# A change to a kernel

A Trainium2 kernel in Tile for eight cores. Each change is traced through the code before it is run; then its result is given, and at the end why.

## The inputs

From the reference program:

~~~python
kernel_name = 'mk_conv_attn_hybrid_d2_conv_nchw128_r2_43427f'
~~~

The reference program's inputs, by name, type and shape, before any split over the cores:

~~~text
x: bfloat16 [16, 64, 32, 32]
L0_conv_w_i2s: bfloat16 [128, 64]
L0_conv_w_left: bfloat16 [128, 32, 2]
L0_conv_b_left: bfloat16 [128]
L0_conv_w_right: bfloat16 [128, 32, 2]
L0_conv_b_right: bfloat16 [128]
L0_conv_w_skip: bfloat16 [64, 32]
L0_conv_b_skip: bfloat16 [64]
L1_attn_W_in: bfloat16 [64, 256]
L1_attn_W_delta: bfloat16 [128, 128]
L1_attn_W_B: bfloat16 [128, 128]
L1_attn_W_C: bfloat16 [128, 128]
L1_attn_W_out: bfloat16 [128, 64]
L1_attn_A: bfloat16 [128, 128]
L1_attn_D: bfloat16 [128]
L1_ffn_gate_w: bfloat16 [32, 64]
L1_ffn_gate_b: bfloat16 [32]
L1_ffn_weight1: bfloat16 [32, 65, 256]
L1_ffn_weight2: bfloat16 [32, 257, 64]
~~~

## The kernel

This version passes the check below. Parts that the changes do not touch are left out, as marked.

~~~python
from concourse import bass, mybir, masks
BF = mybir.dt.bfloat16
F32 = mybir.dt.float32
AF = mybir.ActivationFunctionType
OP = mybir.AluOpType
ENG = mybir.EngineType
_STOP = None
def input_shard_spec():
    return {"x": (("core_a", "core_b", "hbm"), None, None, None)}
def _lstm_weights(nc, ins, w, lw):
    t = {}
    t["wl"] = lw.tile([128, 32, 2], BF, name="wl")
    t["wr"] = lw.tile([128, 32, 2], BF, name="wr")
    t["wi"] = lw.tile([128, 64], BF, name="wi")
    t["ws"] = lw.tile([64, 32], BF, name="ws")
    t["brow"] = lw.tile([1, 4, 128], BF, name="brow")
    t["bsk16"] = lw.tile([128, 1], BF, name="bsk16")
    nc.sync.dma_start(out=t["wl"][:], in_=ins["L0_conv_w_left"][:, :, :])
    nc.scalar.dma_start(out=t["wr"][:], in_=ins["L0_conv_w_right"][:, :, :])
    nc.sync.dma_start(out=w["xT"][:], in_=ins["x"][:, :, :, :].rearrange("b c h w -> (b c) (h w)"))
    nc.scalar.dma_start(out=t["wi"][:], in_=ins["L0_conv_w_i2s"][:, :])
    for s in range(4):
# ... lines 23 to 29 left out
def _load_rest(nc, ins, w, sb, lw, ud):
    win = []
    for b in range(2):
        t = sb.tile([128, 256], BF, name=f"win{b}")
# ... lines 34 to 36 left out
    wcat = sb.tile([128, 3, 128], BF, name="wcat")
    nc.sync.dma_start(out=wcat[:, 0, :], in_=ins["L1_attn_W_B"][:, :])
    nc.sync.dma_start(out=wcat[:, 1, :], in_=ins["L1_attn_W_delta"][:, :])
    wc = sb.tile([128, 128], BF, name="wc")
    nc.sync.dma_start(out=wc[:], in_=ins["L1_attn_W_C"][:, :])
    A = sb.tile([128, 128], BF, name="A")
    nc.sync.dma_start(out=A[:], in_=ins["L1_attn_A"][:, :])
    gw = sb.tile([32, 64], BF, name="gw")
    nc.sync.dma_start(out=gw[:], in_=ins["L1_ffn_gate_w"][:, :])
    gb16 = sb.tile([64, 1], BF, name="gb16")
# ... lines 47 to 51 left out
    w2b = sb.tile([16, 2, 64], BF, name="w2b")
    nc.sync.dma_start(out=w2b[:], in_=ins["L1_ffn_weight2"][:, 256:257, :].rearrange("(p e) h o -> p e (h o)", e=2))
    bm = sb.tile([32, 2], BF, name="bm")
# ... lines 55 to 57 left out
    me16 = sb.tile([128, 64], BF, name="me16")
# ... lines 59 to 63 left out
    zero = lw.tile([128, 1056], BF, name="zero")
# ... lines 65 to 69 left out
    mean_w = sb.tile([128, 128], F32, name="mean_w")
# ... lines 71 to 73 left out
    mean16 = sb.tile([128, 128], BF, name="mean16")
    nc.gpsimd.tensor_copy(out=mean16[:], in_=mean_w[:])
    eps = sb.tile([128, 1], F32, name="eps")
    nc.gpsimd.memset(eps[:], 1e-5)
    nc.gpsimd.tensor_copy(out=wcat[:, 2, :], in_=w["ident"][:])
    mask = sb.tile([128, 32], BF, name="mask")
    for q in range(4):
        nc.gpsimd.tensor_copy(out=mask[q * 32:q * 32 + 32, :], in_=w["ident"][q * 32:q * 32 + 32, q * 32:q * 32 + 32])
    adg = sb.tile([128, 32, 128], BF, name="adg")
    nc.gpsimd.tensor_mul(adg[:], A[:].unsqueeze(1).to_broadcast([128, 32, 128]), mask[:].unsqueeze(2).to_broadcast([128, 32, 128]))
    onesq = sb.tile([128, 128], BF, name="onesq")
    nc.gpsimd.memset(onesq[:], 1.0)
    kqj = "p (q k j) -> p k q j"
    wz = []
    for b in range(2):
        t = sb.tile([128, 128], BF, name=f"wz{b}")
        nc.gpsimd.tensor_scalar(out=t[:].rearrange("p (k q j) -> p k q j", k=4, q=4), in0=win[b][:, 128:256].rearrange(kqj, k=4, q=4), scalar1=0.5, scalar2=None, op0=OP.mult)
        wz.append(t)
    gb = sb.tile([64, 1], F32, name="gb")
    nc.gpsimd.tensor_copy(out=gb[:], in_=gb16[:])
    gcat = sb.tile([32, 2, 64], BF, name="gcat")
    for b in range(2):
        nc.gpsimd.tensor_copy(out=gcat[:, b, :], in_=gw[:])
    gqs = [[sb.tile([128, 4, 128], BF, name=f"gq{i}{t}") for t in range(2)] for i in range(2)]
    mds = [sb.tile([128, 768], BF, name=f"md{i}") for i in range(3)]
    for t in gqs[0] + gqs[1] + mds:
        nc.gpsimd.memset(t[:], 0.0)
    w.update(bm=bm, me16=me16, mask=mask, mean16=mean16, win=win, wcat=wcat, wc=wc, mean=mean_w, eps=eps, adg=adg, onesq=onesq, wz=wz, gb=gb, gcat=gcat, w2b=w2b, gqs=gqs, mds=mds)
def _lstm(nc, tc, ins, w, sb, lw, lt, x1):
    xT = w["xT"]
    wl, wr, wi, ws, brow = lt["wl"], lt["wr"], lt["wi"], lt["ws"], lt["brow"]
    wt = [lw.tile([128, 4, 128], BF, name=f"wt{t}") for t in range(2)]
    whL = lw.tile([128, 4, 128], BF, name="whL")
    whR = lw.tile([128, 4, 128], BF, name="whR")
    skL = lw.tile([128, 128], BF, name="skL")
    skR = lw.tile([128, 128], BF, name="skR")
    dl = [lw.tile([128, 33, 34], BF, name=f"dl{i}") for i in range(2)]
    hb = [lw.tile([128, 33, 32], BF, name=f"hb{i}") for i in range(2)]
# ... lines 112 to 117 left out
    cat = lw.tile([128, 3, 128], BF, name="cat")
    cats = lw.tile([64, 4, 32], BF, name="cats")
    xm = lw.tile([128, 32, 32], BF, name="xm")
# ... lines 121 to 127 left out
    with tc.psum_pool(name="lp0", bufs=1) as lp0:
        p = lp0.tile([128, 128], BF, name="tph")
# ... lines 130 to 135 left out
        for tap in range(2):
            p = lp0.tile([128, 128], BF, name=f"tp{tap}")
            nc.tensor.transpose(p[:], cat[:, tap, :], w["ident"][:])
            for s in range(4):
                r = slice(s * 32, s * 32 + 32)
                nc.scalar.copy(wt[tap][r, :, r], p[r, :].rearrange("p (q f) -> p q f", q=4))
    cst = lw.tile([128, 32, 32], BF, name="cst")
    with tc.psum_pool(name="lp", bufs=1) as lp, tc.sbuf_pool(name="ls", bufs=3) as ls:
        pre = [lp.tile([128, 4, 256], F32, name=f"pre{k}") for k in range(4)]
        with tc.manual_schedule(engines={ENG.PE}):
            for k in range(4):
                cs = slice(k * 256, k * 256 + 256)
                for q in range(4):
                    nc.tensor.matmul(pre[k][:, q, :], whL[:, q, :], xT[:, cs], start=(q % 2 == 0), stop=True, skip_group_check=True)
                    nc.tensor.matmul(pre[k][:, q, :], whR[:, q, :], xm[:].rearrange("p h w -> p (h w)")[:, cs], start=False, stop=True, skip_group_check=True)
                for q in range(4):
                    nc.tensor.matmul(pre[k][:, q, :], brow[0:1, q, :], w["ones"][:, 0:256], start=False, stop=True, skip_group_check=True)
        for t in range(32):
            cur, prv = t % 2, (t + 1) % 2
            for k in range(4):
                rs = slice(k * 8, k * 8 + 8)
                rs1 = slice(k * 8 + 1, k * 8 + 9)
                sg = ls.tile([128, 4, 8, 32], BF, name="sg")
                nc.scalar.activation(sg[:].rearrange("p q h w -> p (q h w)"), pre[k][:].rearrange("p q n -> p (q n)"), AF.Sigmoid)
                cc = cst[:, rs, :]
                if t == 0:
                    nc.vector.tensor_mul(cc, sg[:, 2], sg[:, 3])
                else:
                    ig = ls.tile([128, 8, 32], BF, name="ig")
                    nc.vector.tensor_mul(ig[:], sg[:, 2], sg[:, 3])
                    nc.vector.tensor_mul(cc, cc, sg[:, 1])
                    nc.vector.tensor_add(cc, cc, ig[:])
                th = ls.tile([128, 8, 32], BF, name="th")
                nc.scalar.activation(th[:], cc, AF.Tanh)
                hn = hb[cur][:, rs1, :]
                nc.vector.tensor_mul(hn, sg[:, 0], th[:])
                if t < 31:
                    nc.vector.tensor_sub(dl[cur][:, rs1, 2:34], hn, hb[prv][:, rs1, :])
            for k in range(4):
                if t < 31:
                    for q in range(4):
                        o = pre[k][:, q, :].rearrange("p (h w) -> p h w", h=8)
                        nc.tensor.matmul(o, wt[0][:, q, :], dl[cur][:, k * 8:k * 8 + 8, 1:33], start=False, stop=True, skip_group_check=True)
                        nc.tensor.matmul(o, wt[1][:, q, :], dl[cur][:, k * 8 + 1:k * 8 + 9, 1:33], start=False, stop=True, skip_group_check=True)
            if t == 0:
                _load_rest(nc, ins, w, sb, lw, w["ud"])
                nc.gpsimd.tensor_copy(out=cats[:], in_=ws[:].unsqueeze(1).to_broadcast([64, 4, 32]))
                bsk = lw.tile([128, 1], F32, name="bsk")
                nc.gpsimd.tensor_copy(out=bsk[:], in_=lt["bsk16"][:])
                won = sb.tile([128, 64], BF, name="won")
                nc.sync.dma_start(out=won[:], in_=ins["L1_attn_W_out"][:, :])
                perm = sb.tile([128, 128], BF, name="perm")
                nc.gpsimd.tensor_copy(out=perm[:].rearrange("p (k q j) -> p k q j", k=4, q=4), in_=w["ident"][:].rearrange("p (q k j) -> p k q j", k=4, q=4))
                wo = sb.tile([128, 2, 128], BF, name="wo")
                nc.gpsimd.memset(wo[:], 0.0)
                gT = sb.tile([128, 64], F32, name="gT")
                nc.gpsimd.memset(gT[:], 0.0)
                w2bT = sb.tile([128, 16], F32, name="w2bT")
                woc = sb.tile([128, 2, 128], BF, name="woc")
                nc.gpsimd.memset(woc[:], 0.0)
                w.update(perm=perm, wo=wo, woc=woc, gT=gT, w2bT=w2bT)
    hf = hb[1]
    hrev = lw.tile([128, 32, 32], BF, name="hrev")
    with tc.psum_pool(name="lp2", bufs=1) as lp2:
        nc.scalar.activation(w["warm"][:], w["eps"][0:1, :], AF.Ln)
        p = lp2.tile([128, 64], BF, name="tps")
        nc.tensor.transpose(p[:], cats[:].rearrange("p s f -> p (s f)"), w["ident"][0:64, 0:64])
        for s in range(4):
            r = slice(s * 32, s * 32 + 32)
            c0 = (s % 2) * 64
            nc.scalar.copy((skL if s < 2 else skR)[r, c0:c0 + 64], p[r, :])
        for c in range(2):
            nc.vector.tensor_copy(out=hrev[:, c * 16:c * 16 + 16], in_=hf[:, c * 16:c * 16 + 16, ::-1])
            p = lp2.tile([128, 512], F32, name=f"sk{c}")
# ... lines 210 to 213 left out
        pw = lp2.tile([128, 64], F32, name="pw")
        nc.tensor.matmul(pw[:], w["perm"][:], won[:], start=True, stop=True)
        for b in range(2):
            nc.scalar.copy(w["wo"][:, b, b * 64:b * 64 + 64], pw[:])
        wm = lw.tile([128, 1], F32, name="wm")
        nc.vector.tensor_reduce(out=wm[:], in_=pw[:], axis=mybir.AxisListType.X, op=OP.add)
        nc.vector.tensor_scalar(out=wm[:], in0=wm[:], scalar1=-1.0 / 64, scalar2=None, op0=OP.mult)
        for b in range(2):
            nc.scalar.activation(w["woc"][:, b, b * 64:b * 64 + 64], pw[:], AF.Identity, bias=wm[:])
        p = lp2.tile([128, 32], BF, name="pgt")
        nc.tensor.transpose(p[:], w["gcat"][:].rearrange("p b c -> p (b c)"), w["ident"][0:32, 0:32])
        for b in range(2):
            nc.scalar.copy(w["gT"][b * 64:b * 64 + 64, :].rearrange("p (e b l) -> p e b l", e=2, b=2)[:, :, b, :], p[b * 64:b * 64 + 64, :].rearrange("p (l e) -> p e l", e=2))
        p = lp2.tile([128, 16], BF, name="pwb")
        nc.tensor.transpose(p[:], w["w2b"][:].rearrange("p e o -> p (e o)"), w["ident"][0:16, 0:16])
        nc.scalar.copy(w["w2bT"][:], p[:])
def _ssm(nc, tc, ins, w, x1, xn, finish):
    ud, wcat, wc, adg, perm, wo, mds, gqs = (w[n] for n in ("ud", "wcat", "wc", "adg", "perm", "wo", "mds", "gqs"))
    with tc.sbuf_pool(name="sw", bufs=1) as sw:
        xs = sw.tile([128, 2, 8, 2, 64], BF, name="xs")
        zs = sw.tile([128, 2, 2, 512], BF, name="zs")
        d3 = sw.tile([128, 3, 2, 512], BF, name="d3")
        CT = sw.tile([128, 2, 2, 512], BF, name="CT")
        D1 = sw.tile([128, 2, 2, 512], BF, name="D1")
        nc.gpsimd.memset(D1[:], 0.0)
        def front(lp, m0, m1, xs_pool_op):
            n = (m1 - m0) * 64
            cs = slice(m0 * 128, m1 * 128)
            ms = slice(m0, m1)
            hs = slice(m0 * 64, m1 * 64)
            pf = lp()
            for b in range(2):
                nc.tensor.matmul(pf[b][:, 0:2 * n], w["win"][b][:, 0:128], xn[:, cs], start=True, stop=True, skip_group_check=True)
                v = pf[b][:, 0:2 * n].rearrange("p (m l t) -> p t m l", m=m1 - m0, t=2)
                if b:
                    nc.vector.tensor_copy(out=xs[:, :, ms, b, :], in_=v)
                else:
                    nc.scalar.copy(xs[:, :, ms, b, :], v)
            pf = lp()
            for b in range(2):
                for t in range(2):
                    nc.tensor.matmul(pf[b][:, t * n:t * n + n], wcat[:, 1, :], xs[:, t, ms, b, :], start=True, stop=True, skip_group_check=True)
                v = pf[b][:, 0:2 * n].rearrange("p (t l) -> p t l", t=2)
                if b:
                    nc.vector.tensor_copy(out=d3[:, 0:2, b, hs], in_=v)
                else:
                    nc.scalar.copy(d3[:, 0:2, b, hs], v)
                xs_pool_op.tensor_add(d3[:, 2, b, hs], d3[:, 0, b, hs], d3[:, 1, b, hs])
        with tc.psum_pool(name="lnp", bufs=1) as lp, tc.psum_pool(name="sp0", bufs=2) as sp0, tc.sbuf_pool(name="sz", bufs=1) as sz:
            ce = sz.tile([128, 1024], F32, name="ce")
            sq = sz.tile([128, 1024], BF, name="sq")
            rs = sz.tile([128, 1024], F32, name="rs")
            pv = lp.tile([128, 1024], F32, name="pv")
            pm = lp.tile([128, 1024], F32, name="pm")
# ... lines 268 to 275 left out
            nc.scalar.activation(rs[:], rs[:], AF.Exp, scale=-0.5)
            nc.vector.tensor_mul(xn[:, 0:128], ce[:, 0:128], rs[:, 0:128])
            nc.vector.tensor_mul(xn[:, 128:512], ce[:, 128:512], rs[:, 128:512])
            nc.gpsimd.tensor_mul(xn[:, 512:1024], ce[:, 512:1024], rs[:, 512:1024])
            nc.sync.dma_start(out=w["ced"][:, :], in_=ce[:])
            def lpa():
                return [sp0.tile([128, 512], F32, name=f"pf{b}") for b in range(2)]
            front(lpa, 0, 1, nc.vector)
            front(lpa, 1, 4, nc.gpsimd)
        with tc.sbuf_pool(name="sA", bufs=6, reuse_waits="tile") as sA, tc.sbuf_pool(name="sB", bufs=5, reuse_waits="tile") as sB, \
             tc.sbuf_pool(name="sc", bufs=2, reuse_waits="tile") as sc, tc.sbuf_pool(name="sd", bufs=1, reuse_waits="tile") as sd, \
             tc.psum_pool(name="pa", bufs=2, reuse_waits="tile") as pa, tc.psum_pool(name="pb", bufs=3, reuse_waits="tile") as pb, \
             tc.psum_pool(name="py", bufs=1, reuse_waits="tile") as py:
            side, sideD = {}, {}
            def at(d, i, f):
                d.setdefault(i, []).append(f)
            def back(c, b, i0):
                cs = slice(c * 512, c * 512 + 512)
                ms = slice(c * 4, c * 4 + 4)
                hs = slice(c * 256, c * 256 + 256)
                h = {}
                def s0():
                    pg = pa.tile([128, 2, 256], F32, name="pg")
                    for t in range(2):
                        nc.tensor.matmul(pg[:, t], wc[:], xs[:, t, ms, b, :], start=True, stop=True, skip_group_check=True)
                    nc.scalar.copy(CT[:, b, :, hs], pg[:])
                def s1():
                    h["z"] = pa.tile([128, 512], F32, name="pg")
                    nc.tensor.matmul(h["z"][:], w["wz"][b][:], xn[:, cs], start=True, stop=True)
                    h["sg"] = sd.tile([128, 512], BF, name="sg")
                    nc.scalar.activation(h["sg"][:], h["z"][:], AF.Tanh)
                def s2():
                    v = "p (l t) -> p t l"
                    nc.vector.scalar_tensor_tensor(out=zs[:, b, :, hs], in0=h["sg"][:].rearrange(v, t=2), scalar=1.0, in1=h["z"][:].rearrange(v, t=2), op0=OP.add, op1=OP.mult)
                def s3():
                    h["p5"] = pa.tile([128, 4, 64], F32, name="pg")
                    nc.tensor.matmul(h["p5"][:], wcat[:, 0, :], xs[:, 0, ms, b, :], start=True, stop=True)
                def s4():
                    G = sd.tile([128, 4, 64], BF, name="G")
                    nc.vector.tensor_mul(G[:], xs[:, 0, ms, b, :], h["p5"][:])
                    h["CG"] = sd.tile([128, 256], BF, name="CG")
                    nc.gpsimd.tensor_mul(h["CG"][:], G[:].rearrange("p m l -> p (m l)"), CT[:, b, 0, hs])
                def s5():
                    h["p6"] = pa.tile([128, 256], F32, name="pg")
                    nc.tensor.matmul(h["p6"][:], w["onesq"][:], h["CG"][:], start=True, stop=True)
                def s6():
                    nc.vector.tensor_mul(D1[:, b, 0, hs], d3[:, 0, b, hs], h["p6"][:])
                at(side, i0, s0)
                at(side, i0 + 1, s1)
                at(sideD, i0 + 1, s2)
                at(side, i0 + 2, s3)
                at(sideD, i0 + 2, s4)
                at(side, i0 + 5, s5)
                at(sideD, i0 + 5, s6)
            def front2(i0):
                h = {}
                ms, hs = slice(4, 8), slice(256, 512)
                def f0(b):
                    pg = pa.tile([128, 512], F32, name="pg")
                    nc.tensor.matmul(pg[:], w["win"][b][:, 0:128], xn[:, 512:1024], start=True, stop=True)
                    nc.scalar.copy(xs[:, :, ms, b, :], pg[:].rearrange("p (m l t) -> p t m l", m=4, t=2))
                def f1(b):
                    pg = pa.tile([128, 2, 256], F32, name="pg")
                    for t in range(2):
                        nc.tensor.matmul(pg[:, t], wcat[:, 1, :], xs[:, t, ms, b, :], start=True, stop=True, skip_group_check=True)
                    nc.scalar.copy(d3[:, 0:2, b, hs], pg[:])
                    nc.gpsimd.tensor_add(d3[:, 2, b, hs], d3[:, 0, b, hs], d3[:, 1, b, hs])
                for b in range(2):
                    at(side, i0 + 2 * b, lambda b=b: f0(b))
                    at(side, i0 + 4 + 2 * b, lambda b=b: f1(b))
            back(0, 0, 1)
            back(0, 1, 7)
            front2(18)
            back(1, 0, 34)
            back(1, 1, 42)
            toks, Ss, P1s, yps = {}, {}, {}, {}
            aas, a12s, injs, pxs, b1s, m1s = {}, {}, {}, {}, {}, {}
            build = []
            def tok(m):
                res = []
                pt = pa.tile([128, 2, 512], F32, name="pg")
                for t in range(2):
                    nc.tensor.matmul(pt[:, t, 0:384], xs[:, t, m].rearrange("p b l -> p (b l)"), wcat[:].rearrange("p a n -> p (a n)"), start=True, stop=True, skip_group_check=True)
                tk = sc.tile([128, 2, 384], BF, name="tk")
                nc.scalar.copy(tk[:], pt[:, :, 0:384])
                for t in range(2):
                    U = sc.tile([128, 32, 128], BF, name=f"U{t}")
                    Gq = gqs[m % 2][t]
                    res.append((Gq, U))
                    if m:
                        db = ud[m % 2][t]
                        nc.sync.dma_start(out=db[:, :].rearrange("q (j s) -> q j s", j=32)[:, :, 0:128], in_=tk[:, t, 128:256])
                        for q in range(4):
                            nc.sync.dma_start(out=U[q * 32:q * 32 + 32], in_=db[q:q + 1, 0:131072].rearrange("a (j l d) -> (a j) l d", j=32, l=32))
                    for q in (0, 2, 1, 3):
                        r = slice(q * 32, q * 32 + 32)
                        eng = nc.gpsimd if m or q % 2 else nc.vector
                        eng.tensor_mul(Gq[r, q, :], tk[r, t, 0:128], tk[r, t, 256:384])
                def ubuild(k):
                    for t in range(2):
                        eng = nc.gpsimd if k else nc.vector
                        uv = res[t][1][:].rearrange("p l (q k j) -> p k l q j", q=4, k=4)[:, k]
                        dv = tk[:, t, 128:256].rearrange("p (q k j) -> p k q j", q=4, k=4)[:, k]
                        eng.tensor_mul(uv, dv.unsqueeze(1).to_broadcast([128, 32, 4, 8]), w["mask"][:].unsqueeze(2).unsqueeze(3).to_broadcast([128, 32, 4, 8]))
                if m == 0:
                    build.append(ubuild)
                toks[m] = res
            yorder = [(b, t, l) for t in (1, 0) for b in range(2) for l in range(32)]
            yq = []
            def ymm(wu, idx):
                b, t, l = yorder[idx]
                src = (P1s if t == 0 else Ss)[wu][:, b, :, l]
                nc.tensor.matmul(yps[wu][:, b, t, l:l + 1], src, CT[:, b, t, wu * 32 + l:wu * 32 + l + 1], start=False, stop=True, skip_group_check=True)
            def ynext():
                if yq:
                    ymm(*yq.pop(0))
            def yinit(wu):
                yp = py.tile([128, 2, 2, 32], F32, name="yp")
                yps[wu] = yp
                nc.tensor.matmul(yp[:], perm[:], D1[:, :, :, wu * 32:wu * 32 + 32], start=True, stop=True, skip_group_check=True)
            def yfin(wu):
                zv = zs[:, :, :, wu * 32:wu * 32 + 32]
                nc.vector.tensor_mul(zv, zv, yps[wu][:])
            def mdset(wu):
                cp = (lambda o, i: nc.vector.tensor_copy(out=o, in_=i)) if wu == 0 else (lambda o, i: nc.sync.dma_start(out=o, in_=i))
                md = mds[wu % 3]
                ps = slice(wu * 32, wu * 32 + 32)
                for q in range(4):
                    r = slice(q * 32, q * 32 + 32)
                    cp(md[r, q * 128:q * 128 + 128].rearrange("p (t b l) -> p t b l", t=2, b=2), d3[r, 0:2, :, ps])
                    o = md[r, 512 + (q // 2) * 128:640 + (q // 2) * 128].rearrange("p (b q l) -> p b q l", b=2, q=2)
                    cp(o[:, :, q % 2, :], d3[r, 2, :, ps])
            def evac(s):
                return s % 4 == 3
            def u_view(s, t):
                wu, g = s // 8, s % 8
                k, h = g // 2, g % 2
                G, U = toks[wu // 2][t]
                return G, U[:].rearrange("p l (q k j) -> p q k j l", q=4, k=4)[:, h * 2:h * 2 + 2, k]
            def arg(s, part):
                wu, g = s // 8, s % 8
                k, h = g // 2, g % 2
                md = mds[wu % 3]
                ops = []
                hold = {}
                def alloc():
                    hold["pg"] = pa.tile([128, 1024], F32, name="pg")
                    if part == 0:
                        aas[s] = sA.tile([128, 16, 2, 2, 32], BF, name="aa")
                    elif part == 2:
                        a12s[s] = sB.tile([128, 2, 16, 32], F32, name="a12")
                    elif part == 3:
                        b1s[s] = sd.tile([128, 2, 16, 32], BF, name="b1")
                def mm(j):
                    if j == 0:
                        alloc()
                    pg = hold["pg"]
                    if part < 2:
                        nc.tensor.matmul(pg[:, j * 256:j * 256 + 256], adg[:, k * 8 + part * 4 + j, :], md[:, h * 256:h * 256 + 256], start=True, stop=True, skip_group_check=True)
                    elif part == 2:
                        nc.tensor.matmul(pg[:, j * 128:j * 128 + 128], adg[:, k * 8 + j, :], md[:, 512 + h * 128:640 + h * 128], start=True, stop=True, skip_group_check=True)
                    else:
                        G, uv = u_view(s, 0)
                        nc.tensor.matmul(pg[:, j * 512:j * 512 + 512].rearrange("p (q j l) -> p q j l", q=2, j=8), G[:, j * 2 + wu % 2, :], uv, start=True, stop=True, skip_group_check=True)
                    ynext()
                    if j == n - 1:
                        if part < 2:
                            aav = aas[s][:].rearrange("p (q a j) t b l -> p a q j (t b l)", q=2, a=2)
                            nc.scalar.activation(aav[:, part], pg[:].rearrange("p (j q x) -> p q j x", j=4, q=2), AF.Exp)
                        elif part == 2:
                            nc.scalar.activation(a12s[s][:].rearrange("p b (q j) l -> p (b q) j l", q=2), pg[:].rearrange("p (j x l) -> p x j l", j=8, x=4), AF.Exp)
                        else:
                            nc.scalar.copy(b1s[s][:].rearrange("p b d l -> p (b d l)"), pg[:])
                n = (4, 4, 8, 2)[part]
                return [lambda j=j: mm(j) for j in range(n)]
            def run(ops):
                for o in ops:
                    o()
            def injms(s):
                wu, g = s // 8, s % 8
                if wu:
                    injs[s] = sB.tile([128, 2, 16], BF, name="inj")
                    nc.gpsimd.tensor_mul(injs[s][:], a12s[s][:, :, :, 0], Ss[wu - 1][:, :, g * 16:g * 16 + 16, 31])
                if s > 2:
                    nc.gpsimd.memset(a12s[s][:, :, :, 0:1], 0.0)
            def bx1(i):
                s, b = i // 2, i % 2
                if evac(s):
                    return
                G, uv = u_view(s, 0)
                pxs[i] = pb.tile([128, 16, 32], F32, name="px")
                nc.tensor.matmul(pxs[i][:].rearrange("p (q j) l -> p q j l", q=2), G[:, b * 2 + (s // 8) % 2, :], uv, start=True, stop=True, skip_group_check=True)
            def m1(i):
                s, b = i // 2, i % 2
                if not evac(s):
                    nc.vector.tensor_mul(pxs[i][:], aas[s][:, :, 1, b, :], pxs[i][:])
                elif b == 0:
                    m1s[s] = sd.tile([128, 2, 16, 32], BF, name="m1")
                    nc.vector.tensor_mul(m1s[s][:], aas[s][:, :, 1, :, :].rearrange("p d b l -> p b d l"), b1s[s][:])
            def bx2(i):
                s, b = i // 2, i % 2
                wu = s // 8
                if evac(s):
                    pxs[i] = pb.tile([128, 16, 32], F32, name="px")
                G, uv = u_view(s, 1)
                px = pxs[i]
                pv = px[:].rearrange("p (q j) l -> p q j l", q=2)
                if evac(s):
                    nc.tensor.matmul(pv, G[:, b * 2 + wu % 2, :], uv, start=True, stop=True, skip_group_check=True)
                    nc.tensor.matmul(px[:], w["ident"][:], m1s[s][:, b], start=False, stop=True, skip_group_check=True)
                else:
                    nc.tensor.matmul(pv, G[:, b * 2 + wu % 2, :], uv, start=False, stop=True, skip_group_check=True)
                if wu:
                    nc.tensor.matmul(px[:, :, 0], w["ident"][:], injs[s][:, b, :], start=False, stop=True, skip_group_check=True)
            def scan(i):
                s, b = i // 2, i % 2
                wu, g = s // 8, s % 8
                if s < 3 and b == 0:
                    nc.vector.memset(a12s[s][:, :, :, 0:1], 0.0)
                nc.vector.tensor_tensor_scan(Ss[wu][:, b, g * 16:g * 16 + 16, :].rearrange("p d l -> p (d l)"), a12s[s][:, b].rearrange("p d l -> p (d l)"), pxs[i][:].rearrange("p d l -> p (d l)"), 0.0, op0=OP.mult, op1=OP.add)
            def p1c(s):
                wu, g = s // 8, s % 8
                gs = slice(g * 16, g * 16 + 16)
                if g == 0:
                    P1s[wu] = sc.tile([128, 2, 128, 32], BF, name="P1")
                if wu:
                    a1 = aas[s][:, :, 0, :, :].rearrange("p d b l -> p b d l")
                    nc.gpsimd.tensor_mul(P1s[wu][:, :, gs, 0], a1[:, :, :, 0], Ss[wu - 1][:, :, gs, 31])
                else:
                    nc.gpsimd.memset(P1s[wu][:, :, gs, 0:1], 0.0)
            def p1(s):
                wu, g = s // 8, s % 8
                gs = slice(g * 16, g * 16 + 16)
                a1 = aas[s][:, :, 0, :, :].rearrange("p d b l -> p b d l")
                nc.gpsimd.tensor_mul(P1s[wu][:, :, gs, 1:32], a1[:, :, :, 1:32], Ss[wu][:, :, gs, 0:31])
            with tc.manual_schedule(engines={ENG.PE, ENG.DVE, ENG.Pool, ENG.Activation}):
# ... lines 512 to 522 left out
                for part in range(3):
                    run(arg(1, part))
                bx2(0)
                build[0](2)
                for part in range(3):
                    run(arg(2, part))
                build[0](3)
                for i in range(256):
                    s = i // 2
                    wu, g = s // 8, s % 8
                    if i % 16 == 0:
                        Ss[wu] = sc.tile([128, 2, 128, 32], BF, name="S")
                        if wu and wu < 15:
                            mdset(wu + 1)
                    if wu % 2 == 0 and i % 16 == 8 and wu < 14:
                        tok(wu // 2 + 1)
                    for f in side.get(i, ()):
                        f()
                    if i + 2 < 256:
                        bx1(i + 2)
                    if i + 1 < 256:
                        m1(i + 1)
                    if wu:
                        if i % 16 == 0:
                            yinit(wu - 1)
                        yq.extend((wu - 1, n) for n in range((i % 16) * 10, min(128, (i % 16) * 10 + 10)))
                    pre, post = [], []
                    if s + 3 < 128:
                        ev = arg(s + 3, 3) if evac(s + 3) else []
                        if i % 2 == 0:
                            A0, A1 = arg(s + 3, 0), arg(s + 3, 1)
                            if ev:
                                pre, post = A0, A1
                            else:
                                pre, post, rest = A0, A1[:2], A1[2:]
                                B = arg(s + 3, 2)
                            if ev:
                                rest, B = [], arg(s + 3, 2)
                        elif ev:
                            pre, post = B, ev
                        else:
                            pre, post = rest + B[:3], B[3:]
                    early = evac(s) and i % 2 == 0
                    if early:
                        bx2(i + 1)
                    run(pre)
                    if i + 1 < 256 and not early:
                        bx2(i + 1)
                    run(post)
                    while yq:
                        ynext()
                    scan(i)
                    for f in sideD.get(i, ()):
                        f()
                    if i % 16 == 13 and wu:
                        yfin(wu - 1)
                    if i % 2:
                        if s + 1 < 128:
                            p1c(s + 1)
                        if s + 3 < 128:
                            injms(s + 3)
# ... lines 584 to 588 left out
        with tc.sbuf_pool(name="late", bufs=1, reuse_waits="tile") as late:
            _moe(nc, tc, ins, w, x1, zs, late, finish)
def _moe(nc, tc, ins, w, x1, zs, mw, finish):
    wo, woc = w["wo"], w["woc"]
    ce1 = mw.tile([128, 1024], F32, name="ce1")
    nc.sync.dma_start(out=ce1[:], in_=w["ced"][:, :])
    w1 = mw.tile([65, 32, 256], BF, name="w1")
    nc.sync.dma_start(out=w1[:], in_=ins["L1_ffn_weight1"][:, :, :].rearrange("e d h -> d e h"))
    w2 = mw.tile([128, 2, 32, 64], BF, name="w2")
    for hh in range(2):
        nc.sync.dma_start(out=w2[:, hh], in_=ins["L1_ffn_weight2"][:, hh * 128:hh * 128 + 128, :].rearrange("e h o -> h e o"))
    ce = mw.tile([128, 1024], F32, name="ce2")
    t2 = mw.tile([128, 1024], F32, name="t2")
    sq = mw.tile([128, 1024], BF, name="sq2")
    cb = mw.tile([128, 1024], BF, name="cb2")
    lg = mw.tile([64, 1024], F32, name="lg")
    rs = mw.tile([64, 1024], F32, name="rs2")
    XT = mw.tile([128, 8, 128], BF, name="XT")
    WT = mw.tile([128, 8, 64], BF, name="WT")
    t16 = mw.tile([64, 16], F32, name="t16")
    p65 = mw.tile([65, 32, 2], BF, name="p65")
    nc.gpsimd.memset(p65[64:65], 1.0)
    mine = [mw.tile([128, 512], BF, name=f"mine{c}") for c in range(2)]
    halves = [slice(0, 512), slice(512, 1024)]
    with tc.psum_pool(name="mp0", bufs=1, reuse_waits="tile") as mp:
        v = "p (l t) -> p t l"
        pv = mp.tile([64, 1024], F32, name="pv2")
        plg = mp.tile([64, 1024], F32, name="plg")
        pc = [mp.tile([128, 2, 256], F32, name=f"pc{c}") for c in range(2)]
        po = [mp.tile([128, 2, 256], F32, name=f"po{c}") for c in range(2)]
        for c, cs in enumerate(halves):
            hs = slice(c * 256, c * 256 + 256)
            for b in range(2):
                nc.tensor.matmul(pc[c][:], woc[:, b, :], zs[:, b, :, hs], start=(b == 0), stop=(b == 1))
            nc.vector.tensor_add(ce[:, cs].rearrange(v, t=2), pc[c][:], ce1[:, cs].rearrange(v, t=2))
            nc.scalar.activation(sq[:, cs], ce[:, cs], AF.Square)
        for c, cs in enumerate(halves):
# ... lines 626 to 629 left out
        for c, cs in enumerate(halves):
            nc.tensor.matmul(plg[:, cs], w["gT"][:], ce[:, cs], start=True, stop=True)
        for c, cs in enumerate(halves):
            nc.vector.tensor_mul(lg[:, cs], rs[:, cs], plg[:, cs])
            nc.vector.max(out=t16[:, c * 8:c * 8 + 8], in_=lg[:, cs])
        for c, cs in enumerate(halves):
            hs = slice(c * 256, c * 256 + 256)
            px = pc[c][:].rearrange("p t l -> p (t l)").bitcast(BF)[:, 0:512]
            for i in range(4):
                nc.tensor.transpose(px[:, i * 128:i * 128 + 128], cb[:, c * 512 + i * 128:c * 512 + i * 128 + 128], w["ident"][:])
            nc.scalar.copy(XT[:, c * 4:c * 4 + 4].rearrange("p i c -> p (i c)"), px)
            for b in range(2):
                nc.tensor.matmul(po[c][:], wo[:, b, :], zs[:, b, :, hs], start=(b == 0), stop=(b == 1))
        top = mw.tile([64, 8], F32, name="top")
        nc.vector.max(out=top[:], in_=t16[:])
        off = mw.tile([64, 2], F32, name="off")
        nc.vector.tensor_tensor(out=off[:, 0:1], in0=top[:, 0:1], in1=w["gb"][:], op=OP.add)
        nc.vector.tensor_tensor(out=off[:, 1:2], in0=w["gb"][:], in1=off[:, 0:1], op=OP.subtract)
        pr = mw.tile([64, 1024], F32, name="pr")
        pr2 = mw.tile([64, 1024], F32, name="pr2")
        top8 = mw.tile([64, 8], F32, name="top8")
        sm = mw.tile([64, 1], F32, name="sm")
# ... lines 652 to 655 left out
        Wt = mw.tile([64, 1024], BF, name="Wt")
        Wr = mw.tile([64, 1024], BF, name="Wr")
        for c, cs in enumerate(halves):
# ... lines 659 to 661 left out
        rsm = mw.tile([64, 1], F32, name="rsm")
        nc.vector.reciprocal(rsm[:], sm[:])
        dg = mw.tile([64, 64], BF, name="dg")
        nc.vector.tensor_scalar(out=dg[:], in0=w["ident"][0:64, 0:64], scalar1=rsm[:], scalar2=None, op0=OP.mult)
        Wn = mw.tile([64, 1024], BF, name="Wn")
        for c, cs in enumerate(halves):
            nc.vector.tensor_add(t2[:, cs].rearrange(v, t=2), po[c][:], x1[:, cs].rearrange(v, t=2))
        nc.vector.tensor_scalar(out=Wn[:], in0=Wt[:], scalar1=rsm[:], scalar2=None, op0=OP.mult)
    G = mw.tile([128, 2, 32, 2], BF, name="Ge")
    oT = mw.tile([128, 2, 16], BF, name="oT")
    obd = mw.tile([64, 2, 64], BF, name="obd")
    with tc.psum_pool(name="mp1", bufs=1, reuse_waits="tile") as mp:
        pw = mp.tile([128, 8, 64], F32, name="pw")
        for c in range(2):
            for i in range(c * 4, c * 4 + 4):
                nc.tensor.matmul(pw[:, i, :], Wr[:, i * 128:i * 128 + 128], dg[:], start=True, stop=True, skip_group_check=True)
        nc.vector.tensor_copy(out=WT[:], in_=pw[:])
        for b in range(2):
            pp = mp.tile([64, 2, 16], F32, name=f"pp{b}")
# ... lines 681 to 683 left out
        ph = mp.tile([128, 2, 32, 2], F32, name="ph")
        for hh in range(2):
            for e in range(32):
                nc.tensor.matmul(ph[:, hh, e, :], w1[:, e, hh * 128:hh * 128 + 128], p65[:, e, :], start=True, stop=True, skip_group_check=True)
        nc.scalar.activation(G[:], ph[:], AF.Gelu)
        pq = mp.tile([128, 16, 2, 2], F32, name="pq")
        for l in range(16):
            for hh in range(2):
                nc.tensor.matmul(pq[:, l], w2[:, hh, 2 * l:2 * l + 2, :].rearrange("p e o -> p (e o)"), G[:, hh, 2 * l:2 * l + 2, :], start=(hh == 0), stop=(hh == 1), skip_group_check=True)
        for e2 in range(2):
            r = slice(e2 * 64, e2 * 64 + 64)
            nc.vector.tensor_add(oT[r], pq[r, :, e2, :].rearrange("p l b -> p b l"), w["w2bT"][r].unsqueeze(1).to_broadcast([64, 2, 16]))
        pe = mp.tile([32, 128], BF, name="pe")
# ... lines 697 to 699 left out
        for c, cs in enumerate(halves):
            p = mp.tile([128, 512], F32, name=f"pm{c}")
# ... lines 702 to 704 left out
        for c, cs in enumerate(halves):
            nc.vector.tensor_copy(out=mine[c][:], in_=t2[:, cs])
    finish(mine, mw)
def _finish(nc, tc, out, gather, mine, mw):
    if not gather:
        for c in range(2):
            nc.sync.dma_start(out=out[0:2, :, c * 16:c * 16 + 16, :].rearrange("b c h w -> (b c) (h w)"), in_=mine[c][:])
        return
    every = [mw.tile([128, 8, 512], BF, name=f"every{c}") for c in range(2)]
    with tc.collective(replica_groups=[list(range(8))], shared_outs=[every[0][:], every[1][:]], sems=2) as cc:
# ... lines 715 to 720 left out
def _body(tc, ins, outs, gather):
    nc = tc.nc
    out = outs[0]
    with tc.sbuf_pool(name="g", bufs=1) as sb, tc.tile_pool(name="dram", bufs=1, space=bass.MemoryType.DRAM) as dp:
        w = {}
        w["ud"] = [[dp.tile([4, 135168], BF, name=f"ud{i}{t}") for t in range(2)] for i in range(2)]
        w["ced"] = dp.tile([128, 1024], F32, name="ced")
        w["xT"] = sb.tile([128, 1024], BF, name="xT")
        x1 = sb.tile([128, 1024], F32, name="x1")
        xb = sb.tile([128, 1024], BF, name="xb")
        ident = sb.tile([128, 128], BF, name="ident")
        masks.make_identity(nc, ident[:])
        ones = sb.tile([1, 512], BF, name="ones")
        nc.gpsimd.memset(ones[:], 1.0)
        warm = sb.tile([1, 1], F32, name="warm")
        w.update(ident=ident, ones=ones, warm=warm)
        nc.scalar.activation(warm[:], ones[0:1, 0:1], AF.Sigmoid)
        with tc.sbuf_pool(name="lw", bufs=1) as lw:
            lt = _lstm_weights(nc, ins, w, lw)
            _lstm(nc, tc, ins, w, sb, lw, lt, x1)
        _ssm(nc, tc, ins, w, x1, xb, lambda mine, mw: _finish(nc, tc, out, gather, mine, mw))
def kernel(tc, ins, outs):
    _body(tc, ins, outs, True)
~~~

## The check

Each version is built for the chip and then run in the instruction-level simulator with its race detector on. The run must end, and the outputs must be finite and agree with the reference within bounds. A version can fail by a data race, a semaphore race, a deadlock, NaN or inf, wrong values, a read of memory that it has not written, or a refusal by the build. The simulator fills memory that was never written with NaN and refuses most reads of bytes that still belong to an earlier tile. Tile gives a tile its slot at its first write; tiles of one tag take their slots in the order in which the code first writes them, while other ready work may be reordered; a deadlock over slots is found when the kernel is built.

## Change 1, to the kernel above

~~~diff
--- before.py
+++ after.py
@@ -286,68 +286,66 @@
              tc.sbuf_pool(name="sc", bufs=2, reuse_waits="tile") as sc, tc.sbuf_pool(name="sd", bufs=1, reuse_waits="tile") as sd, \
              tc.psum_pool(name="pa", bufs=2, reuse_waits="tile") as pa, tc.psum_pool(name="pb", bufs=3, reuse_waits="tile") as pb, \
              tc.psum_pool(name="py", bufs=1, reuse_waits="tile") as py:
-            side, sideD = {}, {}
-            def at(d, i, f):
-                d.setdefault(i, []).append(f)
-            def back(c, b, i0):
+            side = {}
+            def at(i, f):
+                side.setdefault(i, []).append(f)
+            def spare():
+                return py.tile([128, 512], F32, name="yp")
+            def back(c, b, slots):
                 cs = slice(c * 512, c * 512 + 512)
                 ms = slice(c * 4, c * 4 + 4)
                 hs = slice(c * 256, c * 256 + 256)
                 h = {}
                 def s0():
-                    pg = pa.tile([128, 2, 256], F32, name="pg")
+                    p = spare()
                     for t in range(2):
-                        nc.tensor.matmul(pg[:, t], wc[:], xs[:, t, ms, b, :], start=True, stop=True, skip_group_check=True)
-                    nc.scalar.copy(CT[:, b, :, hs], pg[:])
+                        nc.tensor.matmul(p[:, t * 256:t * 256 + 256], wc[:], xs[:, t, ms, b, :], start=True, stop=True, skip_group_check=True)
+                    nc.scalar.copy(CT[:, b, :, hs], p[:].rearrange("p (t l) -> p t l", t=2))
                 def s1():
-                    h["z"] = pa.tile([128, 512], F32, name="pg")
-                    nc.tensor.matmul(h["z"][:], w["wz"][b][:], xn[:, cs], start=True, stop=True)
-                    h["sg"] = sd.tile([128, 512], BF, name="sg")
-                    nc.scalar.activation(h["sg"][:], h["z"][:], AF.Tanh)
+                    p = spare()
+                    nc.tensor.matmul(p[:], w["wz"][b][:], xn[:, cs], start=True, stop=True)
+                    sg = sd.tile([128, 2, 256], BF, name="sg")
+                    v = p[:].rearrange("p (l t) -> p t l", t=2)
+                    nc.scalar.activation(sg[:], v, AF.Tanh)
+                    nc.scalar.copy(zs[:, b, :, hs], v)
+                    h["sg"] = sg
+                def s1d():
+                    nc.vector.scalar_tensor_tensor(out=zs[:, b, :, hs], in0=h["sg"][:], scalar=1.0, in1=zs[:, b, :, hs], op0=OP.add, op1=OP.mult)
                 def s2():
-                    v = "p (l t) -> p t l"
-                    nc.vector.scalar_tensor_tensor(out=zs[:, b, :, hs], in0=h["sg"][:].rearrange(v, t=2), scalar=1.0, in1=h["z"][:].rearrange(v, t=2), op0=OP.add, op1=OP.mult)
+                    p = spare()
+                    nc.tensor.matmul(p[:, 0:256], wcat[:, 0, :], xs[:, 0, ms, b, :], start=True, stop=True)
+                    h["CG"] = sd.tile([128, 256], BF, name="CG")
+                    nc.scalar.copy(h["CG"][:], p[:, 0:256])
+                    nc.gpsimd.tensor_mul(h["CG"][:], h["CG"][:], CT[:, b, 0, hs])
+                    nc.gpsimd.tensor_mul(h["CG"][:].rearrange("p (m l) -> p m l", m=4), h["CG"][:].rearrange("p (m l) -> p m l", m=4), xs[:, 0, ms, b, :])
                 def s3():
-                    h["p5"] = pa.tile([128, 4, 64], F32, name="pg")
-                    nc.tensor.matmul(h["p5"][:], wcat[:, 0, :], xs[:, 0, ms, b, :], start=True, stop=True)
-                def s4():
-                    G = sd.tile([128, 4, 64], BF, name="G")
-                    nc.vector.tensor_mul(G[:], xs[:, 0, ms, b, :], h["p5"][:])
-                    h["CG"] = sd.tile([128, 256], BF, name="CG")
-                    nc.gpsimd.tensor_mul(h["CG"][:], G[:].rearrange("p m l -> p (m l)"), CT[:, b, 0, hs])
-                def s5():
-                    h["p6"] = pa.tile([128, 256], F32, name="pg")
-                    nc.tensor.matmul(h["p6"][:], w["onesq"][:], h["CG"][:], start=True, stop=True)
-                def s6():
-                    nc.vector.tensor_mul(D1[:, b, 0, hs], d3[:, 0, b, hs], h["p6"][:])
-                at(side, i0, s0)
-                at(side, i0 + 1, s1)
-                at(sideD, i0 + 1, s2)
-                at(side, i0 + 2, s3)
-                at(sideD, i0 + 2, s4)
-                at(side, i0 + 5, s5)
-                at(sideD, i0 + 5, s6)
-            def front2(i0):
-                h = {}
+                    p = spare()
+                    nc.tensor.matmul(p[:, 0:256], w["onesq"][:], h["CG"][:], start=True, stop=True)
+                    nc.scalar.copy(D1[:, b, 0, hs], p[:, 0:256])
+                    nc.gpsimd.tensor_mul(D1[:, b, 0, hs], D1[:, b, 0, hs], d3[:, 0, b, hs])
+                for i, f in zip(slots, (s0, s1, s2, s3)):
+                    at(i, f)
+                at(slots[1] + 2, s1d)
+            def front2(slots):
                 ms, hs = slice(4, 8), slice(256, 512)
                 def f0(b):
-                    pg = pa.tile([128, 512], F32, name="pg")
-                    nc.tensor.matmul(pg[:], w["win"][b][:, 0:128], xn[:, 512:1024], start=True, stop=True)
-                    nc.scalar.copy(xs[:, :, ms, b, :], pg[:].rearrange("p (m l t) -> p t m l", m=4, t=2))
+                    p = spare()
+                    nc.tensor.matmul(p[:], w["win"][b][:, 0:128], xn[:, 512:1024], start=True, stop=True)
+                    nc.scalar.copy(xs[:, :, ms, b, :], p[:].rearrange("p (m l t) -> p t m l", m=4, t=2))
                 def f1(b):
-                    pg = pa.tile([128, 2, 256], F32, name="pg")
+                    p = spare()
                     for t in range(2):
-                        nc.tensor.matmul(pg[:, t], wcat[:, 1, :], xs[:, t, ms, b, :], start=True, stop=True, skip_group_check=True)
-                    nc.scalar.copy(d3[:, 0:2, b, hs], pg[:])
+                        nc.tensor.matmul(p[:, t * 256:t * 256 + 256], wcat[:, 1, :], xs[:, t, ms, b, :], start=True, stop=True, skip_group_check=True)
+                    nc.scalar.copy(d3[:, 0:2, b, hs], p[:].rearrange("p (t l) -> p t l", t=2))
                     nc.gpsimd.tensor_add(d3[:, 2, b, hs], d3[:, 0, b, hs], d3[:, 1, b, hs])
                 for b in range(2):
-                    at(side, i0 + 2 * b, lambda b=b: f0(b))
-                    at(side, i0 + 4 + 2 * b, lambda b=b: f1(b))
-            back(0, 0, 1)
-            back(0, 1, 7)
-            front2(18)
-            back(1, 0, 34)
-            back(1, 1, 42)
+                    at(slots[b], lambda b=b: f0(b))
+                    at(slots[2 + b], lambda b=b: f1(b))
+            back(0, 0, (1, 2, 3, 9))
+            back(0, 1, (4, 5, 7, 12))
+            front2((30, 31, 46, 47))
+            back(1, 0, (62, 63, 78, 79))
+            back(1, 1, (94, 95, 110, 111))
             toks, Ss, P1s, yps = {}, {}, {}, {}
             aas, a12s, injs, pxs, b1s, m1s = {}, {}, {}, {}, {}, {}
             build = []
@@ -390,12 +388,12 @@
                 if yq:
                     ymm(*yq.pop(0))
             def yinit(wu):
-                yp = py.tile([128, 2, 2, 32], F32, name="yp")
+                yp = py.tile([128, 512], F32, name="yp")[:, 0:128].rearrange("p (b t l) -> p b t l", b=2, t=2)
                 yps[wu] = yp
-                nc.tensor.matmul(yp[:], perm[:], D1[:, :, :, wu * 32:wu * 32 + 32], start=True, stop=True, skip_group_check=True)
+                nc.tensor.matmul(yp, perm[:], D1[:, :, :, wu * 32:wu * 32 + 32], start=True, stop=True, skip_group_check=True)
             def yfin(wu):
                 zv = zs[:, :, :, wu * 32:wu * 32 + 32]
-                nc.vector.tensor_mul(zv, zv, yps[wu][:])
+                nc.vector.tensor_mul(zv, zv, yps[wu])
             def mdset(wu):
                 cp = (lambda o, i: nc.vector.tensor_copy(out=o, in_=i)) if wu == 0 else (lambda o, i: nc.sync.dma_start(out=o, in_=i))
                 md = mds[wu % 3]
@@ -536,8 +534,6 @@
                             mdset(wu + 1)
                     if wu % 2 == 0 and i % 16 == 8 and wu < 14:
                         tok(wu // 2 + 1)
-                    for f in side.get(i, ()):
-                        f()
                     if i + 2 < 256:
                         bx1(i + 2)
                     if i + 1 < 256:
@@ -562,17 +558,14 @@
                             pre, post = B, ev
                         else:
                             pre, post = rest + B[:3], B[3:]
-                    early = evac(s) and i % 2 == 0
-                    if early:
-                        bx2(i + 1)
                     run(pre)
-                    if i + 1 < 256 and not early:
+                    if i + 1 < 256:
                         bx2(i + 1)
                     run(post)
                     while yq:
                         ynext()
                     scan(i)
-                    for f in sideD.get(i, ()):
+                    for f in side.get(i, ()):
                         f()
                     if i % 16 == 13 and wu:
                         yfin(wu - 1)
~~~

### Trace

**Step 1, the hunks.**
- Hunk 1a: `sideD` goes. One `side` list remains, with a new `at(i, f)`. `spare()` returns a `[128, 512]` F32 tile of tag `yp` in pool `py` (bufs=1, one 2 KiB bank).
- Hunk 1b: `back(c, b, slots)` moves its PSUM tiles from tag `pg` (pool `pa`) to `yp`. It has stages s0, s1, s1d, s2 and s3, writes `CT`, `sg`, `zs`, `CG` and `D1`, and drops tag `G`. `sg` and `CG` stay in pool `sd` (bufs=1).
- Hunk 1c: `front2(slots)` also uses `spare()`. It writes `xs` for m 4 to 7 and `d3` for 256:512. All five calls get new trip numbers.
- Hunk 2: `yinit` takes a `[128, 512]` tile, slices 0:128 and rearranges it to (b, t, l). `yfin` uses the view directly.
- Hunk 3: the `side` calls before `bx1` are removed.
- Hunk 4: the `early` branch is removed, so `bx2(i + 1)` always follows `run(pre)`. The `side` calls now follow `scan(i)`.

**Step 2, the trip table.** `zip(slots, (s0, s1, s2, s3))` and `at(slots[1] + 2, s1d)` give:
- back(0,0): s0 at 1, s1 at 2, s2 at 3, s1d at 4, s3 at 9.
- back(0,1): s0 at 4, s1 at 5, s2 at 7, s1d at 7 (after s2), s3 at 12.
- front2: f0 at 30 and 31, f1 at 46 and 47.
- back(1,0): 62, 63, 78, 79, with s1d at 65.
- back(1,1): 94, 95, 110, 111, with s1d at 97.

**Step 3, does a spare tile fall inside the life of a `yinit` tile?** `yinit(wu - 1)` runs at `i % 16 == 0` from trip 16, and its last reader `yfin` runs at `i % 16 == 13`. The first eight spares lie in trips 1 to 12, before any `yinit`. The others fall at residues 14 and 15: 30 and 31, 46 and 47, 62 and 63, 78 and 79, 94 and 95, 110 and 111. The two uses alternate, and `while yq: ynext()` empties the `ymm` queue each trip. No conflict here.

**Step 4, are the results ready for their readers?**
- `CT` and `D1` for 0:256 are emitted by trip 12, and `yinit(0)` is at 16.
- `zs` for c=0 is final at trips 4 and 7, and `yfin(0)` is at 29.
- `xs` for m=4 is written at 30 and 31. `tok(4)` comes at wu=6, trip 104.
- `d3` for 256:512 is written at 46 and 47. `mdset(8)` comes at trip 112.
- `D1` for wu=8 is written at 79 and 111. `yinit(8)` is at 144.

The producers precede the readers in code order, so Tile sees these dependencies.

**Step 5, operands.** `spare()` is 512 × 4 = 2048 bytes, one bank. ACT reads PSUM and writes SBUF. The new Pool multiplies touch only `CG`, `CT`, `xs`, `D1` and `d3`, all in SBUF, as required by the Trainium skill's PSUM page, which bars GpSimd from PSUM. `s1d` reads `sg` and `zs`, both in SBUF. The `zs` input and output patterns are identical, so there is no shifted overlap. `yps[wu][:, b, t, l:l + 1]` indexes the four-dimensional view correctly. Nothing illegal shows.

**Step 6, tag `sg` in `sd`, one slot.** Its first tile is written at trip 2 and last read by s1d at 4. The second is written at 5 and read at 7. For c=1 the pairs are 63 to 65 and 95 to 97. The lives do not overlap.

**Step 7, tag `CG` in `sd`, one slot.** Does the second tile start before the first ends?
- First tile CG0: written at trip 3 by `nc.scalar.copy(h["CG"][:], p[:, 0:256])`, then rewritten by two Pool multiplies. Its last read is in back(0,0) s3 at trip 9: `nc.tensor.matmul(p[:, 0:256], w["onesq"][:], h["CG"][:], ...)`.
- Second tile CG1: first written at trip 7, by the same copy in back(0,1) s2.

Trip 7 precedes trip 9, so the lives overlap on one slot. Each `back` call has its own `h`, but both tiles carry `name="CG"` in the same bufs=1 pool, so they share the slot. The copy into CG1 must wait until the trip 9 matmul has read CG0.

In the earlier version CG0 was made at trip 3 and read by s5 at 6, and the next `CG` was made at 9. That schedule had no such overlap.

**Step 8, can the trip 9 matmul run while the trip 7 copy waits?** That matmul writes a `yp` tile obtained by `p = spare()` in s3; call it Y9. Tag `yp` has one slot, and its first writes follow code order: trips 1, 2, 3, 4, 5, 7, 9, 12. Y9 therefore follows Y7, the tile of back(0,1) s2. Y7's only reader is the trip 7 copy `nc.scalar.copy(h["CG"][:], p[:, 0:256])`. The cycle is:
- the trip 7 copy needs the `CG` slot, released by the trip 9 matmul's read of CG0;
- the trip 9 matmul needs the `yp` slot, released by the trip 7 copy's read of Y7.

Each waits for the other. Could reordering break it? Running the trip 9 matmul first would put Y9 ahead of Y7 within one tag, which the tag order excludes. PE and Activation are also under `tc.manual_schedule`, so code order holds on each. No other `yp` or `CG` slot exists.

**Step 9, a second loop through the engines.** With the copy stalled, later Activation work also stalls. That includes the `AF.Exp` evacuations of `pg` tiles at trips 8 and 9, while PE must issue those trips' `arg` matmuls into the two `pg` slots before reaching s3. This adds to the block, but step 8 does not depend on it.

**Step 10, the remaining places.** Later `CG` lives are 12 for the last c=0 read, then 78 to 79, then 110 to 111, with no overlap.

For the removed `early` branch, take s=3, i=6: `bx1(8)` allocates, `bx2(7)` allocates, and px 6 is live until `scan(6)`. Three `pb` tiles fit in bufs=3. `m1s[3]` is written by `m1(6)` at trip 5, before `bx2(6)`. Moving `bx2` after `pre` creates no fault in the printed lines.

Part of the manual block (lines 512 to 522 and 584 to 588 of the kernel) is left out; the cycle involves neither.

**Step 11, weighing.** One fault stands: the `CG` slot and the `yp` slot wait on each other between trips 7 and 9 of the first window. It follows from tile order alone and is met on every schedule. The slots are tracked, so the effect is a wait and not an overwrite or a stale read. The forecast is that the build finds a deadlock over slots before any value is computed.

Verdict before the run: it deadlocks (chance of passing: 3 in 100).

### Result

The version deadlocked.

~~~text
concourse.bass_interp.DeadlockException: Deadlock detected!
Tile CG_3051 (needed by I-3052, InstTensorCopy from kernel.py::318) is waiting for a slot of tag 'CG' (without tag= or offset=, a tile's tag is its name) of pool 'sd' (bufs=1); all of that tag's slots are held by CG_2960.
Tile pg_3095 (needed by I-3096, InstMatmult from kernel.py::432) is waiting for a slot of tag 'pg' (without tag= or offset=, a tile's tag is its name) of pool 'pa' (bufs=2); all of that tag's slots are held by pg_3059, pg_3087.
If the tiles on a line above must be live at the same time, raise bufs= for their tag or give some of them another tag.
Core 0, ins I-3053, InstTensorTensor from kernel.py::319 deadlocked waiting for instruction I-3052, InstTensorCopy from kernel.py::318 to complete in instruction I-3053
Core 0, ins I-3054, InstTensorTensor from kernel.py::320 deadlocked waiting for instruction I-3053, InstTensorTensor from kernel.py::319 to complete in instruction I-3054
Core 0, ins I-3056, InstMemset from kernel.py::503 deadlocked waiting for instruction I-3054, InstTensorTensor from kernel.py::320 to start in instruction I-3056
Core 0, ins I-3057, InstMemset from kernel.py::458 deadlocked waiting for instruction I-3056, InstMemset from kernel.py::503 to start in instruction I-3057
Core 0, ins I-3058, InstTensorTensor from kernel.py::508 deadlocked waiting for instruction I-3057, InstMemset from kernel.py::458 to start in instruction I-3058
Core 0, ins I-3063, InstTensorCopy from kernel.py::358 deadlocked waiting for instruction I-3052, InstTensorCopy from kernel.py::318 to start in instruction I-3063
Core 0, ins I-3065, InstDMACopy from kernel.py::365 deadlocked waiting for instruction I-3063, InstTensorCopy from kernel.py::358 to complete in instruction I-3065
Core 0, ins I-3066, InstDMACopy from kernel.py::367 deadlocked waiting for instruction I-3065, InstDMACopy from kernel.py::365 to complete in instruction I-3066
[cut]
~~~

## Trying a fix

Step 7 found this fault: `CG_3051`, needed by I-3052 at line 318, waits for the one `CG` slot held by `CG_2960`. `pg_3095` at line 432 is the engine-order stall of step 9. A separate slot for each `b` keeps all the new trip numbers.

~~~diff
--- before.py
+++ after.py
@@ -315,5 +315,5 @@
                     p = spare()
                     nc.tensor.matmul(p[:, 0:256], wcat[:, 0, :], xs[:, 0, ms, b, :], start=True, stop=True)
-                    h["CG"] = sd.tile([128, 256], BF, name="CG")
+                    h["CG"] = sd.tile([128, 256], BF, name=f"CG{b}")
                     nc.scalar.copy(h["CG"][:], p[:, 0:256])
                     nc.gpsimd.tensor_mul(h["CG"][:], h["CG"][:], CT[:, b, 0, hs])
~~~

CG0 lives over trips 3 to 9 and 78 to 79, CG1 over 7 to 12 and 110 to 111, so neither overlaps itself. The extra slot takes 512 bytes per partition, just what the dropped `G` tile took in the same pool. The `yp`, `sg` and `px` lives fit by the code. The remaining risks are the added bf16 roundings of z and of both products, and the left-out lines, which weigh lightly. Chance of passing: 88 in 100.

The patched version passed the check.

The run confirms that separate `CG` slots remove the deadlock and that the patched version meets the check's bounds; it was not run on a chip. The patch cures the fault, adds no ordering and keeps every trip number of the change. It gives up 512 bytes per partition, as the forecast counted against the dropped `G`. The `sg` lives do not cross, so no other printed place needs the same mend.

## Why change 1 failed

The rule is that a tag with `bufs=1` can hold one live tile: the next tile's first write waits for the last use of the one before. If that use stands behind the waiting write, through another slot or an engine's fixed order, neither can run. `h` is private to each `back` call, but the slot goes by pool and tag. The kernel before the change was protected by its trips: `CG` written at 3, read at 6, next written at 9. After the change, the trip 9 read that would free `CG_2960` stands on PE behind the trip 8 matmul at line 432. That matmul waits for a `pg` slot, and the evacuations that would free one stand on Activation behind the waiting `CG` copy at line 318.

On a chip. The build stops while the instructions are being ordered, so no program exists and nothing reaches a chip.

The trace in hindsight. The forecast was right. Step 7 decided it and step 8 closed the loop through tag `yp`. The message prints no `yp` wait, because PE stops earlier at `pg`; the printed loop is the one that step 9 set out as an addition, though that step did not name `tok`'s copy at line 358. The patched version keeps the late spares at residues 14 and 15 and the removed `early` branch, and it passed, so the check found no second fault behind the first.

To carry over. When a software-pipelined schedule moves the stages of calls that share a tag, write down the first-write and last-use trip of each tile. If more lives cross than the tag has slots, check whether the freeing use stands behind the waiting write, through another slot or on the engines' fixed orders.
